# A change to a kernel

A Trainium2 kernel in raw Bass. Each change is traced through the code before it is run; then its result is given, and at the end why.

## The inputs

From the reference program:

~~~python
kernel_name = 'mk_recurrent_d2_jaxref_r8_859c8b'
~~~

The reference program's inputs, by name, type and shape:

~~~text
L0_attn_x: float32 [2, 1024, 256]
L0_attn_Wqk: float32 [256, 256]
L0_attn_bqk: float32 [256]
L0_attn_Wv: float32 [256, 256]
L0_attn_bv: float32 [256]
L0_attn_Wu: float32 [256, 256]
L0_attn_bu: float32 [256]
L0_attn_Wo: float32 [256, 256]
L0_attn_bo: float32 [256]
L0_attn_ln_g: float32 [256]
L0_attn_ln_b: float32 [256]
L0_ffn_norm_w: float32 [256]
L0_ffn_gate_w: float32 [32, 256]
L0_ffn_w13: float32 [32, 256, 256]
L0_ffn_w2: float32 [32, 128, 256]
L0_ffn_shared_gate_w: float32 [256, 128]
L0_ffn_shared_up_w: float32 [256, 128]
L0_ffn_shared_down_w: float32 [128, 256]
L1_attn_W_xproj: float32 [160, 256]
L1_attn_W_dt: float32 [256, 128]
L1_attn_b_dt: float32 [256]
L1_attn_A_log: float32 [256, 16]
L1_attn_D_param: float32 [256]
L1_ffn_sw1: float32 [341, 256]
L1_ffn_sw2: float32 [256, 341]
L1_ffn_sw3: float32 [341, 256]
L1_ffn_ew1: float32 [8, 341, 256]
L1_ffn_ew2: float32 [8, 256, 341]
L1_ffn_ew3: float32 [8, 341, 256]
L1_ffn_wr: float32 [8, 256]
~~~

## The kernel

This version passes the check below. Parts that the changes do not touch are left out, as marked.

~~~python
from contextlib import ExitStack
import concourse.bass as bass
from concourse import mybir
F32 = mybir.dt.float32
BF16 = mybir.dt.bfloat16
I32 = mybir.dt.int32
U32 = mybir.dt.uint32
ALU = mybir.AluOpType
ACT = mybir.ActivationFunctionType
AX_X = mybir.AxisListType.X
P = 128
D = 256
KD = D // P
BATCH, SEQ = 2, 1024
TOK = BATCH * SEQ
NT = TOK // P
# ... lines 17 to 26 left out
EPS_LN = 1e-5
EPS_RMS = 1e-6
# ... lines 29 to 43 left out
def later(t, k):
    assert isinstance(t, int) or t.min_val >= k, (t.min_val, k)
    return not isinstance(t, int) or t >= k
def pipeline(eng, n, unroll, *stages, pause=None):
    peel = 1 if min(lead for lead, _ in stages) >= 0 else 2
    def step(i, c):
        for lead, f in stages:
            if not isinstance(i, int) or 0 <= i + lead < n:
                f(i + lead, (c + lead) % unroll)
    for i in range(-max(lead for lead, _ in stages), peel * unroll):
        step(i, i)
    last = n - unroll
    cut = pause[0] // unroll if pause else peel
    for lo, hi in ((peel, cut), (cut, last // unroll)):
        if hi > lo:
            with eng.Fori(lo, hi, 1) as block:
                for c in range(unroll):
                    step(block * unroll + c, c)
        if pause and lo == peel:
            pause[1]()
    for i in range(last, n - min(lead for lead, _ in stages)):
        step(i, i)
def two_layers(nc, x, w_qvu, b_qvu, w_o, rows4, gate0, moe0, moe1, w_xproj, w_dt, per_channel, wr, out):
# ... lines 67 to 69 left out
    with ExitStack() as ctx:
        def sb(name, shape, dt=F32):
            return ctx.enter_context(nc.sbuf_tensor(name, shape, dt))
        def sem(name):
            return ctx.enter_context(nc.semaphore(name))
        class Area:
            def __init__(self, tensor, at=0):
                self.tensor, self.at = tensor, at
            def take(self, *shape, dt=F32, parts=P):
                n = 1
                for s in shape:
                    n *= s
                floats = n if dt in (F32, I32, U32) else n // 2
                v = self.tensor[0:parts, self.at:self.at + floats]
                self.at += floats
                if dt != F32:
                    v = v.bitcast(dt)
                if len(shape) == 2:
                    v = v.rearrange("p (a b) -> p a b", a=shape[0])
                if len(shape) == 3:
                    v = v.rearrange("p (a b c) -> p a b c", a=shape[0], b=shape[1])
                return v
        W = sb("W", [P, SLOTS0 * WIDTH0])
        X = sb("X", [P, NT, D])
        AR_H = sb("AR_H", [P, NT * D])
        AR_T = sb("AR_T", [P, NT * D])
        AR_U = sb("AR_U", [P, NT * D])
        R = sb("R", [P, 6144])
        H = AR_H[:, :].rearrange("p (t d) -> p t d", t=NT)
        U = AR_U[:, :].rearrange("p (t d) -> p t d", t=NT)
        XT = AR_T[:, :].rearrange("p (k n) -> p k n", k=KD)
        DELTA = AR_H[:, :].rearrange("p (k n) -> p k n", k=KD)
        DU = AR_U[:, :].rearrange("p (k n) -> p k n", k=KD)
        MB_SIZE = 1024 + 512 + 2 * H1P + 2 * 3 * P + 1024
        MB = Area(sb("MB", [P, MB_SIZE]))
        ROWS = MB.take(4, D)
        ROWS_T = MB.take(2, D)
        HID = MB.take(2, H1P)
        HID_T = MB.take(2, 3 * P)
        OUTS = MB.take(4, D)
        MC = Area(MB.tensor)
        DIAG = MC.take(2, K0 * P)
        BASE = MC.take(2, D)
        XN1_S = MC.take(4, D)
        TOP1 = MC.take(NT, 8)
        TOP1_ID = MC.take(NT, 8, dt=U32)
        TOP1_IDF = MC.take(NT, 8)
# ... lines 117 to 123 stand in the diff
        BELOW = CO.take(P, dt=BF16)
        ONES = CO.take(P, dt=BF16)
        PICK = CO.take(2 * N_STATE, dt=BF16)
        IOTA_E = CO.take(E0)
        IOTA_T = CO.take(R0)
        STEPS = CO.take(NT)
        WEIGHT = CO.take(NT, K0)
        SLOT_IN = CO.take(K0, NT, dt=I32)
        SLOT_OUT = CO.take(K0, NT, dt=I32)
        W_AT = CO.take(TILES0 + 4, dt=I32)
        STAT = CO.take(4, 6)
        AGGR = CO.take(4, 2)
        MEAN_VAR = CO.take(NT, 2)
        RSTD = CO.take(NT)
        TOTAL = CO.take(NT)
        RRMS = CO.take(NT)
# ... lines 140 to 150 stand in the diff
        GATE0 = RA.take(KD, E0)
        B_QVU = RA.take(3 * D)
        ROW4 = RA.take(4, D)
        B_O, LN_G, LN_B, NORM_W = (ROW4[:, i, :] for i in range(4))
        TOP = RA.take(NT, 8)
        TOP_ID = RA.take(NT, 8, dt=U32)
        TOP_IDF = RA.take(NT, 8)
        XN_S = RA.take(2, D)
        H_S = RA.take(2, D)
        HT_S = RA.take(2, D)
        SMALL = RA.take(5, E0)
        assert RA.at <= 6144
        RC = Area(R)
        GOT = RC.take(4, K0 + 1, D)
        TANH = RC.take(2, D)
        XT1_S = RC.take(2, D)
        assert RC.at <= 6144
        RS = Area(R)
        C_SB = RS.take(2, SEQ)
        DA = RS.take(2, SEQ)
        Z = RS.take(2, SEQ)
        RD = Area(R)
        DELTA_R = RD.take(TOK)
        BC = RD.take(TOK)
        BC_HI = RD.take(TOK, dt=BF16)
        assert RD.at <= 6144
        WA = Area(W, LATE0 * WIDTH0)
        XT_S = WA.take(2, D)
        PRE = WA.take(2, 3 * D)
        ELU = WA.take(2, D)
        TH = WA.take(2, 2 * D)
        Q_S = WA.take(2, D)
        V_S = WA.take(2, D)
        QT_S = WA.take(2, D)
        Z_S = WA.take(2, D)
# ... lines 186 to 191 stand in the diff
        W_DT = WB.take(D)
        W_XP = WB.take(KD, RANK + 96)
        WR = WB.take(KD, E1)
        BC3 = WB.take(TOK, dt=BF16)
        assert WB.at <= SLOTS0 * WIDTH0
        PS = ctx.enter_context(nc.psum_tensor("PS", [P, 8, 512], F32))
        MIX_BANKS = ({"rows": (0, 5), "up": (1, 2), "hid": 3, "outs": (4, 6)},
                     {"rows": (0, 0), "up": (1, 1), "hid": 3, "outs": (4, 4)})
        O_BANKS = (0, 1, 6, 7)
# ... lines 201 to 207 stand in the diff
        rows_copied, h_stored = sem("rows_copied"), sem("h_stored")
        v_step = sem("v_step")
        h_ready, turned0, evac0, logits0 = sem("h_ready"), sem("turned0"), sem("evac0"), sem("logits0")
        st_a, st_b, st_c, xn_s_done = sem("st_a"), sem("st_b"), sem("st_c"), sem("xn_s_done")
        class Routing:
            def __init__(self, n):
                self.top, self.top_id = sem(f"top{n}"), sem(f"top_id{n}")
                self.diff, self.exps = sem(f"diff{n}"), sem(f"exps{n}")
                self.mask, self.ranks = sem(f"mask{n}"), sem(f"ranks{n}")
                self.slots, self.experts = sem(f"slots{n}"), sem(f"experts{n}")
                self.scattered = sem(f"scattered{n}")
        r0, r1 = Routing(0), Routing(1)
        xt_staged, qvu_ready, pre_ready, th_ready = sem("xt_staged"), sem("qvu_ready"), sem("pre_ready"), sem("th_ready")
        pre_done, elu_step, qv_ready = sem("pre_done"), sem("elu_step"), sem("qv_ready")
        kv_added, q_turned, qt_saved, kv_ready = sem("kv_added"), sem("q_turned"), sem("qt_saved"), sem("kv_ready")
        qt_staged, o_ready, z_step, z_ready = sem("qt_staged"), sem("o_ready"), sem("z_step"), sem("z_ready")
        z_turned, zt_ready, wo_done, s_ready = sem("z_turned"), sem("zt_ready"), sem("wo_done"), sem("s_ready")
        o_sums, o_stats, o_dev = sem("o_sums"), sem("o_stats"), sem("o_dev")
        class Mixture:
            def __init__(self, n):
# ... lines 228 to 233 left out
                self.half = sem(f"m{n}_half")
# ... lines 235 to 248 left out
                if n == 0:
                    self.base = sem("c0_base")
                    self.xn = sem("c0_xn")
                    self.turned = sem("c0_turned")
                    self.xt = sem("c0_xt")
                    self.logits = sem("c0_logits")
                else:
                    self.y_staged = sem("c1_y_staged")
                    self.y_rows = sem("c1_y_rows")
        c0, c1 = Combine(0), Combine(1)
        w1_loaded, small1_loaded, xn1_stored, out_stored = sem("w1_loaded"), sem("small1_loaded"), sem("xn1_stored"), sem("out_stored")
        xz_ready, dr_ready, bc_copied, bc_step, bc3_ready = sem("xz_ready"), sem("dr_ready"), sem("bc_copied"), sem("bc_step"), sem("bc3_ready")
        dl_psum, dl_exp, dl_max, dl_ln, dl_step, du_ready = sem("dl_psum"), sem("dl_exp"), sem("dl_max"), sem("dl_ln"), sem("dl_step"), sem("du_ready")
        a_exp, a_ready, act_step = sem("a_exp"), sem("a_ready"), sem("act_step")
        c_spread, b_spread, c_copied, da_ready = sem("c_spread"), sem("b_spread"), sem("c_copied"), sem("da_ready")
        bu_ready, scanned, hc_ready, y_added = sem("bu_ready"), sem("scanned"), sem("hc_ready"), sem("y_added")
        block = ctx.enter_context(nc.Block())
        def tiles_of(dram, t, n):
# ... lines 267 to 273 stand in the diff
            sp.dma_start(B_QVU, b_qvu[None, :].broadcast_to([P, 3 * D])).then_inc(attn_w_loaded, 16)
            sp.dma_start(W_O, w_o).then_inc(attn_w_loaded, 16)
            sp.wait_ge(zero_ready, 1)
            for j in range(R0 // 4):
                sp.dma_start(tiles_of(rows0, NT + 4 * j, 4), OUTS).then_inc(zero_filled, 16)
            sp.dma_start(W[:, 0:LATE0 * WIDTH0], moe0[:, 0:LATE0 * WIDTH0]).then_inc(w0_loaded, 16)
            sp.wait_ge(rows_copied, NT)
            sp.dma_start(tiles_of(rows0, 0, NT), H).then_inc(h_stored, 16)
            sp.wait_ge(s_ready, NT)
            def load_w0(first, n):
                at = bass.ds(first * WIDTH0, n * WIDTH0)
                sp.dma_start(W[:, at], moe0[:, at]).then_inc(w0_late, 16)
            def run_mixture(m, rows, outs, tiles, first_ready, routed_ready, between):
                def load(t, c):
                    if later(t, 4):
                        sp.wait_ge(m.turned, t - 2)
                    sp.dma_start(ROWS[:, c:c + 2, :], tiles_of(rows, t, 2)).then_inc(m.loaded[c // 2], 16)
# ... lines 291 to 314 left out
            def combine(c, outs, between):
                for i in range(4):
                    sp.dma_start(GOT[:, i, 0, :], outs[i * P:(i + 1) * P, :]).then_inc(c.shared[i], 16)
                with sp.Fori(1, NT // 4, 1) as b:
                    between(b)
                    for i in range(4):
                        sp.wait_ge(c.acc, 4 * b + (i - 3))
                        sp.dma_start(GOT[:, i, 0, :], outs[bass.ds((4 * b + i) * P, P), :]).then_inc(c.shared[i], 16)
            def load_w1(slot):
                at = bass.ds(slot * WIDTH1, WIDTH1)
                sp.dma_start(W[:, at], moe1[:, at]).then_inc(w1_loaded, 16)
# ... lines 326 to 337 left out
            assert late_slots % 2 == 0
# ... lines 339 to 365 left out
            for g in range(4):
                sp.wait_ge(c1.x, 4 * g + 4)
                sp.dma_start(out[:, 4 * g:4 * g + 4, :], X[:, 4 * g:4 * g + 4, :]).then_inc(out_stored, 16)
            sp.wait_ge(out_stored, 64)
        @block.gpsimd
        def _(pool):
# ... lines 372 to 377 left out
            pool.memset(EPS_COL, EPS_LN)
# ... lines 379 to 400 left out
            pool.iota(STEPS, pattern=[[P, NT]], base=0, channel_multiplier=0,
                      allow_small_or_imprecise_dtypes=True).then_inc(consts_ready, 1)
            def keep_h(t, c):
                pool.wait_ge(h_ready, t + 1)
                pool.wait_ge(consts_ready, 1)
                pool.tensor_copy(H[:, bass.ds(t, 1), :], H_S[:, c:c + 1, :]).then_inc(rows_copied, 1)
            pipeline(pool, NT, 2, (0, keep_h))
            def scatter(src, rows, choices, tiles, done):
                for t in range(NT):
                    for k in range(choices):
                        pool.indirect_dma_start(
                            out=rows, out_offset=bass.IndirectOffsetOnAxis(ap=SLOT_IN[:, k, t:t + 1], axis=0),
# ... lines 413 to 416 left out
            pool.wait_ge(rows_copied, NT)
            scatter(H, rows0, K0, TILES0, r0.scattered)
            def gather(c, outs, choices):
                for t in range(NT):
# ... lines 421 to 423 left out
                    for k in range(choices):
                        pool.indirect_dma_start(
                            out=GOT[:, i, 1 + k, :], out_offset=None, in_=outs,
                            in_offset=bass.IndirectOffsetOnAxis(ap=SLOT_OUT[:, k, t:t + 1], axis=0)).then_inc(c.got[i], 16)
# ... lines 428 to 433 left out
            def times_c(u, c):
                pool.wait_ge(scanned, u + 1)
                pool.wait_ge(c_copied, u + 2 - c % 2)
                pool.tensor_tensor(Z[:, c % 2, :], Z[:, c % 2, :], C_SB[:, c // 2, :], ALU.mult).then_inc(hc_ready, 1)
            pipeline(pool, UNITS, 4, (0, times_c))
# ... lines 439 to 472 left out
        def _(act):
            def save_t(t, c):
                act.wait_ge(turned0, t + 1)
# ... lines 476 to 478 left out
                act.copy(XT[:, :, bass.ds(t * P, P)],
                         PS[:, c, 0:D].rearrange("p (k n) -> p k n", k=KD)).then_inc(evac0, 1)
            pipeline(act, NT, 2, (0, save_t))
# ... lines 482 to 485 left out
            half = NT // BATCH
            def stage_xt(t, c):
                if later(t, 2):
                    act.wait_ge(qvu_ready, t - 1)
                act.wait_ge(evac0, NT)
                act.copy(XT_S[:, c, :].rearrange("p (k n) -> p k n", k=KD),
                         XT[:, :, bass.ds(t * P, P)]).then_inc(xt_staged, 1)
            def tables(t, c):
                act.wait_ge(pre_ready, t + 1)
                if later(t, 2):
                    act.wait_ge(qv_ready, t - 1)
                act.activation(TH[:, c, :], PRE[:, c, D:3 * D], ACT.Tanh, scale=0.5)
                act.activation(ELU[:, c, :], ELU[:, c, :], ACT.Exp).then_inc(th_ready, 1)
            def save_qt(t, c):
                act.wait_ge(q_turned, t + 1)
                act.wait_ge(xt_staged, t + 1)
                act.wait_ge(evac0, NT)
                act.copy(XT[:, :, bass.ds(t * P, P)],
# ... lines 504 to 510 stand in the diff
                act.wait_ge(qt_saved, NT)
                act.copy(QT_S[:, c % 2, :].rearrange("p (k n) -> p k n", k=KD),
                         XT[:, :, bass.ds(t * P, P)]).then_inc(qt_staged, 1)
            def copy_zt(t, c):
                act.wait_ge(z_turned, t + 1)
                if later(t, 2):
                    act.wait_ge(wo_done, t - 1)
                act.copy(ZT_S[:, c % 2, :], PS[:, 2 + c % 2, 0:D]).then_inc(zt_ready, 1)
            def deviation(t, c):
                act.wait_ge(o_stats, t + 1)
                act.activation(STAT[:, 2 + c % 2, 2:3], STAT[:, 2 + c % 2, 1:2], ACT.Sqrt, bias=EPS_COL).then_inc(o_dev, 1)
            pipeline(act, NT, 4, (3, stage_qt), (1, deviation), (0, copy_zt))
            rows_t, tanh, hid_t = mixture_scalar(act, m0, I0, 1, P)
            pipeline(act, TILES0, UNROLL, (2, rows_t), (1, tanh), (0, hid_t))
            def tanh_acc(cm, t, c):
                act.wait_ge(cm.acc, t + 1)
                if later(t, 2):
                    act.wait_ge(cm.x, t - 1)
                act.activation(TANH[:, c % 2, :], PS[:, SUM_BANK + c, 0:D], ACT.Tanh, scale=0.5).then_inc(cm.tanh, 1)
            def diagonals(cm, m, t, i, choices, tiles):
                act.wait_ge(consts_ready, 1)
# ... lines 532 to 538 left out
            def save_xt1(t, i):
# ... lines 540 to 543 left out
                act.copy(XT[:, :, bass.ds(t * P, P)],
                         PS[:, i, 0:D].rearrange("p (k n) -> p k n", k=KD)).then_inc(c0.xt, 1)
            pipeline(act, NT, 4, (2, lambda t, c: diagonals(c0, m0, t, c % 2, K0, TILES0)),
# ... lines 547 to 572 left out
            def decay(u, c):
# ... lines 574 to 578 left out
                act.activation(DA[:, c % 2, :], DELTA[:, c % 2, (c // 2) * SEQ:(c // 2 + 1) * SEQ], ACT.Exp,
                               scale=A_NEG[:, c % 2, bass.ds(n, 1)]).then_inc(da_ready, 1)
            rows_t, tanh, hid_t = mixture_scalar(act, m1, H1P, 3, HB)
            copy_outs = mixture_outs(act, m1)
            pipeline(act, TILES1, UNROLL, (2, rows_t), (1, decay), (1, tanh), (0, hid_t), (2, copy_c), (-1, copy_outs))
# ... lines 584 to 586 left out
            def stage_y(t, i):
# ... lines 588 to 590 left out
                act.copy(XT1_S[:, i, :].rearrange("p (k n) -> p k n", k=KD),
                         XT[:, :, bass.ds(t * P, P)]).then_inc(c1.y_staged, 1)
            pipeline(act, NT, 4, (2, lambda t, c: diagonals(c1, m1, t, c % 2, K1, TILES1)),
                     (2, lambda t, c: stage_y(t, c % 2)), (0, lambda t, c: tanh_acc(c1, t, c)))
        def mixture_vector(dve, m, up, scale_cols):
            bank = MIX_BANKS[m is m1]
            def gate(t, c):
                dve.wait_ge(m.tanh, t + 1)
                hid = HID[:, c % 2, 0:scale_cols]
                dve.scalar_tensor_tensor(out=hid, in0=hid, scalar=1.0, in1=PS[:, bank["up"][c % 2], 0:scale_cols],
                                         op0=ALU.add, op1=ALU.mult).then_inc(m.half, 1)
                dve.wait_ge(m.half, t + 1)
                dve.tensor_tensor(hid, hid, up(c), ALU.mult).then_inc(m.gated, 1)
            return gate
        @block.vector
        def _(dve):
            steps = [0]
            def link(ins):
# ... lines 609 to 616 stand in the diff
                    n[0] += 1
                    ins.then_inc(sem, 1)
                    dve.wait_ge(consts_ready, 1)
                    dve.wait_ge(sem, start + n[0])
                return then, n
            def rsqrt(then, y, v, tmp):
                then(dve.tensor_scalar(y.bitcast(I32), v.bitcast(I32), 1, None, ALU.logical_shift_right))
                then(dve.tensor_scalar(y.bitcast(I32), y.bitcast(I32), -1.0, float(0x5f3759df), ALU.mult, ALU.add))
                for _ in range(3):
                    then(dve.tensor_tensor(tmp, y, y, ALU.mult))
                    then(dve.tensor_tensor(tmp, tmp, v, ALU.mult))
                    then(dve.tensor_scalar(tmp, tmp, -0.5, 1.5, ALU.mult, ALU.add))
# ... lines 629 to 667 stand in the diff
                def pick(t):
                    dve.max(top[:, t, :], logits[:, t * experts:(t + 1) * experts]).then_inc(r.top, 1)
                    dve.wait_ge(r.top, t + 1)
                    dve.max_index(top_id[:, t, :], top[:, t, :],
                                  logits[:, t * experts:(t + 1) * experts]).then_inc(r.top_id, 1)
                for t in range(NT):
                    pick(t)
                dve.wait_ge(r.top_id, NT)
                a = Area(*area)
                chosen = a.take(choices, NT, experts)
                slot = a.take(NT, experts)
                cut = a.take(NT, experts)
                mask = cut.rearrange("p t e -> p (t e)")[:, 0:NT * experts // 2].bitcast(BF16)
                w = WEIGHT[:, :, 0:choices]
                dve.tensor_tensor(w, top[:, :, 0:choices], top[:, :, 0:1].broadcast_to([P, NT, choices]),
                                  ALU.subtract).then_inc(r.diff, 1)
                link(dve.tensor_copy(top_idf, top_id))
# ... lines 685 to 687 left out
                link(last)
                mask3 = mask.rearrange("p (t e) -> p t e", e=experts)
                if choices == 4:
                    dve.tensor_tensor(slot, chosen[:, 0, :, :], chosen[:, 1, :, :], ALU.add)
                    last = dve.tensor_tensor(cut, chosen[:, 2, :, :], chosen[:, 3, :, :], ALU.add)
                    link(last)
                    link(dve.tensor_tensor(slot, slot, cut, ALU.add))
                    dve.tensor_copy(mask3, slot).then_inc(r.mask, 1)
                else:
                    dve.tensor_tensor(mask3, chosen[:, 0, :, :], chosen[:, 1, :, :], ALU.add).then_inc(r.mask, 1)
                dve.wait_ge(r.exps, 1)
                total = small[:, 0, 0:NT] if experts >= NT else TOTAL
                link(dve.tensor_reduce(total, w, AX_X, ALU.add))
                link(dve.reciprocal(total, total))
                link(dve.tensor_scalar(total, total, 0.5, None, ALU.mult))
                link(dve.tensor_tensor(w, w, total[:, :, None].broadcast_to([P, NT, choices]), ALU.mult))
# ... lines 704 to 706 left out
                link(dve.tensor_scalar(counts, count, float(cap), None, ALU.min))
                above = slot.rearrange("p t e -> p (t e)")[:, 0:experts * most].rearrange("p (e m) -> p e m", m=most)
                link(dve.tensor_tensor(above, counts[:, :, None].broadcast_to([P, experts, most]),
                                       STEPS[:, None, 0:most].broadcast_to([P, experts, most]), ALU.is_gt))
                link(dve.tensor_reduce(tiles, above, AX_X, ALU.add))
                link(dve.memset(ones, 1.0))
                link(dve.tensor_tensor_scan(ends, ones, tiles, 0.0, ALU.mult, ALU.add))
                link(dve.tensor_tensor(start, ends, tiles, ALU.subtract))
                link(dve.tensor_scalar(start, start, float(P), float(TOK), ALU.mult, ALU.add))
                rank3 = rank.rearrange("p (t e) -> p t e", e=experts)
                if cap < TOK:
                    link(dve.tensor_scalar(cut, rank3, float(cap - 1), DROPPED, ALU.is_gt, ALU.mult))
                    link(dve.scalar_tensor_tensor(out=slot, in0=rank3, scalar=float(cap - 1), in1=cut,
                                                  op0=ALU.min, op1=ALU.add))
                    link(dve.tensor_tensor(slot, slot, start[:, None, :].broadcast_to([P, NT, experts]), ALU.add))
                else:
                    link(dve.tensor_tensor(slot, rank3, start[:, None, :].broadcast_to([P, NT, experts]), ALU.add))
                for k in range(choices):
                    last = dve.tensor_tensor(chosen[:, k, :, :], chosen[:, k, :, :], slot, ALU.mult)
                link(last)
# ... lines 727 to 729 left out
                link(dve.tensor_reduce(mine, chosen, AX_X, ALU.add))
                if cap < TOK:
                    dve.tensor_scalar(over, mine, DROPPED, -DROPPED, ALU.is_ge, ALU.mult)
                    link(dve.tensor_copy(SLOT_IN[:, 0:choices, :], mine))
                    link(dve.tensor_tensor(mine, mine, over, ALU.add))
                    link(dve.tensor_copy(SLOT_OUT[:, 0:choices, :], mine))
                else:
                    dve.tensor_copy(SLOT_IN[:, 0:choices, :], mine)
                    link(dve.tensor_copy(SLOT_OUT[:, 0:choices, :], mine))
                b = Area(*area)
# ... lines 740 to 744 left out
                link(dve.tensor_reduce(which, past, AX_X, ALU.add))
                link(dve.tensor_scalar(which, which, float(experts - 1), 1.0, ALU.min, ALU.add))
                dve.tensor_scalar(W_AT[0:1, 1 + NT:1 + NT + routed], which, float(width), None, ALU.mult).then_inc(r.experts, 1)
            dve.wait_ge(consts_ready, 1)
            routing(r0, PS[:, 7, :], logits0, E0, K0, CAP0, R0, TOP, TOP_ID, TOP_IDF, SMALL, (W, RT0),
                    PS[:, 6, :], PS[:, 5, 0:E0], WIDTH0)
            dve.wait_ge(attn_w_loaded, 48)
            dve.wait_ge(r0.experts, 1)
            def bias_qvu(t, c):
                dve.wait_ge(qvu_ready, t + 1)
                if later(t, 2):
                    dve.wait_ge(qv_ready, t - 1)
                for lo, hi, bank in ((0, 2 * D, 0), (2 * D, 3 * D, 1)):
                    last = dve.tensor_tensor(PRE[:, c, lo:hi], PS[:, 2 * c + bank, 0:hi - lo], B_QVU[:, lo:hi], ALU.add)
                last.then_inc(pre_done, 1)
                dve.wait_ge(pre_done, t + 1)
                dve.tensor_scalar(ELU[:, c, :], PRE[:, c, 0:D], 0.0, None, ALU.min).then_inc(pre_ready, 1)
            def make_qvu(t, c):
                dve.wait_ge(th_ready, t + 1)
                if later(t, 2):
                    dve.wait_ge(kv_added, t - 1)
                dve.scalar_tensor_tensor(out=Q_S[:, c, :], in0=PRE[:, c, 0:D], scalar=0.0, in1=ELU[:, c, :],
                                         op0=ALU.max, op1=ALU.add).then_inc(elu_step, 1)
                dve.scalar_tensor_tensor(out=V_S[:, c, :], in0=TH[:, c, 0:D], scalar=1.0, in1=PRE[:, c, D:2 * D],
                                         op0=ALU.add, op1=ALU.mult)
                dve.scalar_tensor_tensor(out=U[:, t, :], in0=TH[:, c, D:2 * D], scalar=1.0, in1=PRE[:, c, 2 * D:3 * D],
                                         op0=ALU.add, op1=ALU.mult)
                dve.wait_ge(elu_step, t + 1)
                dve.tensor_scalar(Q_S[:, c, :], Q_S[:, c, :], -1.0, None, ALU.add).then_inc(qv_ready, 1)
                if isinstance(t, int) and t % (NT // BATCH) == NT // BATCH - 1:
                    keep_heads(t // (NT // BATCH))
            def keep_heads(b):
                dve.wait_ge(kv_added, (b + 1) * NT // BATCH)
                for k in range(KD):
                    last = dve.tensor_tensor(KV[:, b * KD + k, :], PS[:, 4 + k, 0:P], BLOCKS, ALU.mult)
                last.then_inc(kv_ready, 1)
# ... lines 781 to 787 stand in the diff
                if later(t, 2):
                    dve.wait_ge(z_turned, t - 1)
                dve.scalar_tensor_tensor(out=Z_S[:, c % 2, :], in0=PS[:, O_BANKS[c], 0:D], scalar=STAT[:, 2 + c % 2, 0:1],
                                         in1=LN_G, op0=ALU.subtract, op1=ALU.mult).then_inc(z_step, 1)
            def sums_o(t, c):
                dve.wait_ge(o_ready, t + 1)
                dve.bn_stats(STAT[:, c % 2, :], PS[:, O_BANKS[c], 0:D]).then_inc(o_sums, 1)
            def scale(t, c):
                dve.wait_ge(z_step, 3 * t + 2)
                dve.scalar_tensor_tensor(out=Z_S[:, c % 2, :], in0=Z_S[:, c % 2, :], scalar=STAT[:, 2 + c % 2, 2:3],
                                         in1=LN_B, op0=ALU.mult, op1=ALU.add).then_inc(z_step, 1)
            def stats_o(t, c):
                dve.wait_ge(consts_ready, 1)
                dve.wait_ge(o_sums, t + 1)
                dve.bn_aggr(STAT[:, 2 + c % 2, 0:2], STAT[:, c % 2, :]).then_inc(o_stats, 1)
            def times_u(t, c):
                dve.wait_ge(z_step, 3 * t + 3)
                dve.scalar_tensor_tensor(out=Z_S[:, c % 2, :], in0=Z_S[:, c % 2, :], scalar=0.5, in1=U[:, t, :],
                                         op0=ALU.mult, op1=ALU.mult).then_inc(z_ready, 1)
            def make_s(t, c):
                dve.wait_ge(wo_done, t + 1)
                dve.wait_ge(z_ready, t + 1)
                dve.tensor_tensor(U[:, t, :], PS[:, 4 + c % 2, 0:D], B_O, ALU.add).then_inc(s_ready, 1)
            pipeline(dve, NT, 4, (0, centre), (1, sums_o), (0, scale), (1, stats_o), (0, times_u), (-2, make_s))
# ... lines 812 to 814 left out
            pipeline(dve, TILES0, UNROLL, (1, gate), (-1, copy_outs))
            xn_again = sem("xn_again")
            def base0(t, c):
# ... lines 818 to 822 left out
                dve.tensor_scalar(BASE[:, c % 2, :], X[:, t, :], MEAN_VAR[:, t, 0:1], RSTD[:, bass.ds(t, 1)],
                                  ALU.subtract, ALU.mult).then_inc(xn_again, 1)
                dve.wait_ge(c0.shared[c], 4 * t - 4 * c + 16)
                dve.wait_ge(xn_again, t + 1)
                dve.scalar_tensor_tensor(out=BASE[:, c % 2, :], in0=GOT[:, c, 0, :], scalar=0.5, in1=BASE[:, c % 2, :],
                                         op0=ALU.mult, op1=ALU.add).then_inc(c0.base, 1)
            gated, sg_done = sem("gated"), sem("sg_done")
            def new_x(cm, t, c, s, gated, sg_done):
                i = c % 2
                dve.wait_ge(cm.tanh, t + 1)
                dve.scalar_tensor_tensor(out=TANH[:, i, :], in0=TANH[:, i, :], scalar=1.0, in1=PS[:, SUM_BANK + c, 0:D],
                                         op0=ALU.add, op1=ALU.mult).then_inc(gated, 1)
# ... lines 835 to 837 left out
                dve.scalar_tensor_tensor(out=X[:, t, :], in0=TANH[:, i, :], scalar=0.5, in1=X[:, t, :],
                                         op0=ALU.mult, op1=ALU.add).then_inc(cm.x, 1)
            xn1_made, n1, n1_sums = sem("xn1_made"), sem("n1"), sem("n1_sums")
            GROUP_STEPS = 1 + 1 + 14 + 1
            def norm1(t, i):
                if i % 4 != 3:
                    return
                first = t - 3
                then, n = chain(n1, first // 4 * GROUP_STEPS)
                dve.wait_ge(consts_ready, 1)
                dve.wait_ge(c0.x, t + 1)
                for j in range(4):
                    last = dve.bn_stats(STAT[:, j, :], X[:, first + j, :])
                last.then_inc(n1_sums, 4)
                dve.wait_ge(consts_ready, 1)
                dve.wait_ge(n1_sums, t + 1)
                for j in range(4):
# ... lines 855 to 863 stand in the diff
                    if later(u, 4):
                        dve.wait_ge(c0.turned, u - 3)
                    else:
                        dve.wait_ge(m0.down, TILES0)
                        dve.wait_ge(m0.stored[0], 4 * TILES0)
                    dve.tensor_scalar(XN1_S[:, j, :], X[:, u, :], MEAN_VAR[:, u, 0:1], RSTD[:, bass.ds(u, 1)],
                                      ALU.subtract, ALU.mult).then_inc(xn1_made, 1)
                    dve.wait_ge(xn1_made, u + 1)
                    move(XN1[:, u, :], XN1_S[:, j, :]).then_inc(c0.xn, 1)
            pipeline(dve, NT, 4, (2, base0),
                     (0, lambda t, c: new_x(c0, t, c, lambda t, c: dve.tensor_tensor(
                         TANH[:, c % 2, :], TANH[:, c % 2, :], U[:, t, :], ALU.mult), gated, sg_done)),
                     (0, norm1))
            dve.wait_ge(a_exp, 1)
            dve.tensor_scalar(A_NEG, A_NEG, -1.0, None, ALU.mult).then_inc(a_ready, 1)
            routing(r1, PS[:, 7, :], c0.logits, E1, K1, TOK, R1, TOP1, TOP1_ID, TOP1_IDF, SMALL1, (MB.tensor, RT1),
                    PS[:, 6, 0:NT * E1], PS[:, 5, 0:E1], WIDTH1)
            for q in range(3):
                if q == 0:
                    dve.wait_ge(dr_ready, 4)
                link(dve.tensor_copy(BC_HI[0:96, :], BC[0:96, :]))
                part = BC3[32 * q:32 * q + 32, :]
                ins = dve.tensor_copy(part, BC_HI[32 * q:32 * q + 32, :])
                if q < 2:
                    link(dve.tensor_tensor(BC[0:96, :], BC[0:96, :], BC_HI[0:96, :], ALU.subtract))
                else:
                    ins.then_inc(bc3_ready, 1)
            for k in range(KD):
                for j in range(4):
                    n = 4 * k + j
                    dve.wait_ge(dl_psum, n + 1)
                    dve.tensor_scalar(DELTA[:, k, 512 * j:512 * j + 512], PS[:, 4 + n % 4, :], B_DT[:, k:k + 1], 0.0,
                                      ALU.add, ALU.max).then_inc(dl_max, 1)
            for k in range(KD):
                dve.wait_ge(dl_exp, 4 * (k + 1))
                dve.tensor_scalar(DU[:, k, :], DU[:, k, :], 1.0, None, ALU.add).then_inc(dl_step, 1)
            for k in range(KD):
                dve.wait_ge(dl_ln, k + 1)
                link(dve.tensor_tensor(DELTA[:, k, :], DELTA[:, k, :], DU[:, k, :], ALU.add))
                link(dve.tensor_tensor(DU[:, k, :], DELTA[:, k, :], XT[:, k, :], ALU.mult))
                ins = dve.tensor_scalar(XT[:, k, :], XT[:, k, :], D_SKIP[:, k:k + 1], None, ALU.mult)
            ins.then_inc(du_ready, 1)
            dve.wait_ge(du_ready, 1)
            def input_b(u, c):
# ... lines 908 to 911 left out
                dve.tensor_tensor(Z[:, c % 2, :].rearrange("p (a b) -> p a b", a=2),
                                  DU[:, c % 2, lo:lo + SEQ].rearrange("p (a b) -> p a b", a=2),
                                  PS[:, B_BANK:B_BANK + 2, :], ALU.mult).then_inc(bu_ready, 1)
            def scan(u, c):
                dve.wait_ge(da_ready, u + 1)
                dve.wait_ge(bu_ready, u + 1)
                dve.tensor_tensor_scan(Z[:, c % 2, :], DA[:, c % 2, :], Z[:, c % 2, :], 0.0,
                                       ALU.mult, ALU.add).then_inc(scanned, 1)
            def add_y(u, c):
# ... lines 921 to 924 left out
                dve.tensor_tensor(y, y, Z[:, c % 2, :], ALU.add).then_inc(y_added, 1)
            gate = mixture_vector(dve, m1, lambda c: PS[:, 2, 0:H1P], H1P)
            pipeline(dve, TILES1, UNROLL, (-2, add_y), (0, input_b), (0, scan), (1, gate))
# ... lines 928 to 934 left out
            def s1(t, c):
                dve.wait_ge(c1.y_rows, t + 1)
                return dve.tensor_tensor(TANH[:, c % 2, :], TANH[:, c % 2, :], PS[:, Y_BANKS[c], 0:D], ALU.mult)
            pipeline(dve, NT, 4, (0, lambda t, c: new_x(c1, t, c, s1, gated1, sg1_done)))
        def mixture_tensor(pe, m, hidden, blocks, part, width, banks):
# ... lines 940 to 949 left out
            at = {}
            def load(first, n):
                return nc.values_load_multi_w_load_instructions(
                    W_AT[0:1, bass.ds(first + 1, n)], engines=[mybir.EngineType.PE], min_val=0,
                    max_val=(slots - 1) * width, skip_runtime_bounds_check_because="VectorE keeps the table in range")[1]
            def table(t, c):
                if not isinstance(t, int) and c == 0:
                    at.clear()
                    for j, value in enumerate(load(t - 1, UNROLL + 2)):
                        at[j - 1] = value
            def offset(t, step):
                if not isinstance(t, int):
                    return at[step]
                if t not in at:
                    n = min(UNROLL, (TILES0 if m is m0 else TILES1) - t)
                    for j, value in enumerate(load(t, n)):
                        at[t + j] = value
                return at[t]
            def up(t, c):
                e = offset(t, c or UNROLL)
                pe.wait_ge(m.rows_t, t + 1)
                if m is m0:
                    if later(t, 2):
                        pe.wait_ge(m.gated, t - 1)
                    for k in range(KD):
                        last = pe.matmul(PS[:, 1 + c % 2, 0:2 * hidden], ROWS_T[:, c % 2, k * P:(k + 1) * P],
                                         W[:, bass.ds(e + 2 * k * hidden, 2 * hidden)], start=(k == 0), stop=(k == KD - 1))
                else:
                    if later(t, 1):
                        pe.wait_ge(m.gated, t)
                    for half in range(2):
                        for k in range(KD):
                            last = pe.matmul(PS[:, 1 + half, 0:hidden], ROWS_T[:, c % 2, k * P:(k + 1) * P],
                                             W[:, bass.ds(e + (2 * k + half) * hidden, hidden)],
# ... lines 984 to 992 left out
            def down(t, c):
# ... lines 994 to 997 left out
                for k in range(blocks):
                    last = pe.matmul(PS[:, bank["outs"][c % 2], 0:D], HID_T[0:part, c % 2, k * P:(k + 1) * P],
                                     W[0:part, bass.ds(e + KD * 2 * hidden + k * D, D)],
# ... lines 1001 to 1004 left out
        def _(pe):
            pe.wait_ge(consts_ready, 1)
            def turn0(t, c):
                pe.wait_ge(h_ready, t + 1)
                if later(t, 2):
                    pe.wait_ge(evac0, t - 1)
                for i, rows in enumerate((XN_S, H_S)):
# ... lines 1012 to 1014 left out
                last.then_inc(turned0, 1)
            def logits(t, c):
                pe.wait_ge(evac0, t + 1)
                for k in range(KD):
                    last = pe.matmul(PS[:, 7, bass.ds(t * E0, E0)], HT_S[:, c, k * P:(k + 1) * P], GATE0[:, k, :],
                                     start=(k == 0), stop=(k == KD - 1))
                last.then_inc(logits0, 1)
            pe.wait_ge(small_loaded, 32)
            pipeline(pe, NT, 2, (1, turn0), (0, logits))
            def ranks(r, area, experts, choices, rank, count):
                a = Area(*area)
# ... lines 1026 to 1039 left out
            pe.wait_ge(attn_w_loaded, 48)
# ... lines 1041 to 1050 left out
            half = NT // BATCH
            def add_kv(t, c):
# ... lines 1053 to 1057 left out
                if isinstance(t, int) and t == half:
# ... lines 1059 to 1062 left out
                for k in range(KD):
                    last = pe.matmul(PS[:, 4 + k, 0:P], Q_S[:, c, k * P:(k + 1) * P], V_S[:, c, k * P:(k + 1) * P],
                                     start=(isinstance(t, int) and t % half == 0),
                                     stop=(isinstance(t, int) and t % half == half - 1), skip_group_check=True)
                last.then_inc(kv_added, 1)
            for b in range(BATCH):
                pipeline(pe, half, 2, (2, lambda t, c: qvu(t + b * half, c)), (0, lambda t, c: add_kv(t + b * half, c)))
            pe.wait_ge(kv_ready, 2)
            def out_heads(t, c):
# ... lines 1072 to 1074 left out
                for k in range(KD):
                    last = pe.matmul(PS[:, O_BANKS[c], k * P:(k + 1) * P], QT_S[:, c % 2, k * P:(k + 1) * P],
                                     KV[:, t // half * KD + k, :], start=True, stop=True)
# ... lines 1078 to 1093 left out
            pipeline(pe, NT, 4, (2, out_heads), (0, turn_z), (-1, out_proj))
# ... lines 1095 to 1100 left out
            pipeline(pe, TILES0, UNROLL, (0, table), (2, turn), (1, up), (0, turn_hidden), (-1, down),
# ... lines 1102 to 1128 left out
            def logits1(t, c):
                pe.wait_ge(c0.xt, t + 1)
                for k in range(KD):
                    last = pe.matmul(PS[:, 7, bass.ds(t * E1, E1)], XT1_S[:, c % 2, k * P:(k + 1) * P], WR[:, k, :],
                                     start=(k == 0), stop=(k == KD - 1))
                last.then_inc(c0.logits, 1)
            pipeline(pe, NT, 4, (0, lambda t, c: sum_rows(c0, t, c, K0)), (-4, turn1), (-5, logits1))
# ... lines 1136 to 1160 left out
            def spread(row, part, bank):
                return pe.matmul(PS[:, bank, :], PICK[0:96, bass.ds(row, 1)].broadcast_to([96, P]),
# ... lines 1163 to 1176 left out
            pipeline(pe, TILES1, UNROLL, (0, table), (2, turn), (1, up), (1, spread_b), (0, turn_hidden), (2, spread_c),
# ... lines 1178 to 1189 left out
            pipeline(pe, NT, 4, (1, turn_y), (0, lambda t, c: sum_rows(c1, t, c, K1)))
# ... lines 1191 to 1240 left out
~~~

## The check

Each version is built for the chip and then run in the instruction-level simulator with its race detector on. The run must end, and the outputs must be finite and agree with the reference within bounds. A version can fail by a data race, a semaphore race, a deadlock, NaN or inf, wrong values, a read of memory that it has not written, or a refusal by the build. The simulator fills memory that was never written with NaN and refuses most reads of bytes that still belong to an earlier tile. The race detector takes semaphore waits and drains, with what follows from them, as order. Queue order serves between TensorE's matmuls and transposes, except in the row-tile case below; on another engine it does not order a compute instruction's write after an earlier compute instruction's read, whatever the distance. It also counts as data races, when nothing orders them, two engines on one PSUM bank and 32-partition quadrant, reads included; two matmuls from different row tiles of one tiling mode into one bank and quadrant; and two Pool instructions in which different Q7 cores both read or both write the same 16 partitions, the cores being counted from each operand's start partition. A wait on an engine's compute instruction covers its earlier compute instructions. Most reads of SBUF or PSUM bytes last written under another tensor's name are refused, padding included.

## Change 1, to the kernel above

~~~diff
--- before.py
+++ after.py
@@ -117,7 +117,8 @@
         SMALL1 = MC.take(5, E1)
         RT1 = MC.at
         assert RT1 + 4 * NT * E1 <= MB_SIZE
-        CO = Area(sb("CO", [P, 1138 + P]))
+        CO_SIZE = 1266
+        CO = Area(sb("CO", [P, CO_SIZE]))
         IDENT = CO.take(P)
         HALF = CO.take(P)
         BLOCKS = CO.take(P)
@@ -140,11 +141,11 @@
         A_NEG = CO.take(KD, N_STATE)
         B_DT = CO.take(KD)
         D_SKIP = CO.take(KD)
-        VARS = CO.take(2, 4)
-        ROOTS = CO.take(2, 4)
-        PRODS = CO.take(2, 4)
+        VARS = CO.take(4)
+        ROOTS = CO.take(4)
+        PRODS = CO.take(4)
         EPS_COL = CO.take(1)
-        assert CO.at <= 1138 + P
+        assert CO.at <= CO_SIZE
         RA = Area(R)
         W_QVU = RA.take(KD, 3 * D)
         W_O = RA.take(KD, D)
@@ -186,6 +187,10 @@
         ZT_S = WA.take(2, D)
         KV = WA.take(BATCH * KD, P)
         RT0 = WA.at
+        STATS_X = WA.take(NT, 6)
+        VARS_X = WA.take(2, NT)
+        ROOTS_X = WA.take(2, NT)
+        PRODS_X = WA.take(2, NT)
         assert RT0 + R0 * (E0 + 1) <= SLOTS0 * WIDTH0
         WB = Area(W, SLOTS1 * WIDTH1)
         XN1 = WB.take(NT, D)
@@ -201,7 +206,7 @@
         SUM_BANK = 2
         Y_BANKS = (0, 1, 6, 7)
         C_BANK, B_BANK = 5, 6
-        x_loaded, small_loaded, attn_w_loaded = sem("x_loaded"), sem("small_loaded"), sem("attn_w_loaded")
+        x_loaded, small_loaded, attn_w_loaded = [sem(f"x_loaded{g}") for g in range(4)], sem("small_loaded"), sem("attn_w_loaded")
         w0_loaded, w0_late = sem("w0_loaded"), sem("w0_late")
         zero_ready, zero_filled = sem("zero_ready"), sem("zero_filled")
         consts_ready, consts_cleared = sem("consts_ready"), sem("consts_cleared")
@@ -267,7 +272,8 @@
             return dram[bass.ds(t * P, n * P), :].rearrange("(j p) d -> p j d", p=P)
         @block.sync
         def _(sp):
-            sp.dma_start(X[:, :, :], x).then_inc(x_loaded, 16)
+            for g in range(4):
+                sp.dma_start(X[:, 4 * g:4 * g + 4, :], x[:, 4 * g:4 * g + 4, :]).then_inc(x_loaded[g], 16)
             sp.dma_start(ROW4, rows4[None, :, :].broadcast_to([P, 4, D])).then_inc(small_loaded, 16)
             sp.dma_start(GATE0, gate0).then_inc(small_loaded, 16)
             sp.dma_start(W_QVU, w_qvu).then_inc(attn_w_loaded, 16)
@@ -504,7 +510,7 @@
                          PS[:, 6 + c, 0:D].rearrange("p (k n) -> p k n", k=KD)).then_inc(qt_saved, 1)
             for b in range(BATCH):
                 pipeline(act, half, 2, (2, lambda t, c: stage_xt(t + b * half, c)),
-                         (1, lambda t, c: tables(t + b * half, c)), (0, lambda t, c: save_qt(t + b * half, c)))
+                         (0, lambda t, c: save_qt(t + b * half, c)), (2, lambda t, c: tables(t + b * half, c)))
             def stage_qt(t, c):
                 if later(t, 2):
                     act.wait_ge(o_ready, t - 1)
@@ -609,8 +615,6 @@
                 steps[0] += 1
                 ins.then_inc(v_step, 1)
                 dve.wait_ge(v_step, steps[0])
-            dve.wait_ge(x_loaded, 16)
-            dve.wait_ge(small_loaded, 32)
             def chain(sem, start):
                 n = [0]
                 def then(ins):
@@ -629,39 +633,35 @@
                     then(dve.tensor_tensor(y, y, tmp, ALU.mult))
             def move(out, src):
                 return dve.tensor_scalar(out, src, 1.0, None, ALU.mult)
-            NORM_STEPS = 19
-            def norms(g, c):
-                four = bass.ds(4 * g, 4)
-                then, n = chain(st_c, NORM_STEPS * g)
-                for j in range(4):
-                    dve.bn_stats(STAT[:, j, :], X[:, 4 * g + j, :]).then_inc(st_a, 1)
-                dve.wait_ge(consts_ready, 1)
-                dve.wait_ge(st_a, 4 * g + 4)
-                for j in range(4):
-                    dve.bn_aggr(AGGR[:, j, :], STAT[:, j, :]).then_inc(st_b, 1)
-                dve.wait_ge(st_b, 4 * g + 4)
-                move(MEAN_VAR[:, four, :], AGGR)
-                var = AGGR[:, :, 1]
-                then(dve.tensor_scalar(VARS[:, 0, :], var, EPS_LN, None, ALU.add))
-                then(dve.reciprocal(PRODS[:, 0, :], VARS[:, 0, :]))
-                then(dve.tensor_tensor(VARS[:, 1, :], PRODS[:, 0, :], var, ALU.mult))
-                then(dve.tensor_scalar(VARS[:, 1, :], VARS[:, 1, :], EPS_RMS, None, ALU.add))
-                rsqrt(then, ROOTS, VARS, PRODS)
-                move(RSTD[:, four], ROOTS[:, 0, :])
-                then(move(RRMS[:, four], ROOTS[:, 1, :]))
-                assert n[0] == NORM_STEPS
-                for j in range(4):
-                    t = 4 * g + j
-                    if later(t, 2):
-                        dve.wait_ge(turned0, t - 1)
-                        dve.wait_ge(rows_copied, t - 1)
-                    dve.tensor_scalar(XN_S[:, j % 2, :], X[:, t, :], MEAN_VAR[:, t, 0:1], RSTD[:, bass.ds(t, 1)],
-                                      ALU.subtract, ALU.mult).then_inc(xn_s_done, 1)
-                    dve.wait_ge(xn_s_done, t + 1)
-                    dve.scalar_tensor_tensor(out=H_S[:, j % 2, :], in0=XN_S[:, j % 2, :], scalar=RRMS[:, bass.ds(t, 1)],
-                                             in1=NORM_W, op0=ALU.mult, op1=ALU.mult).then_inc(h_ready, 1)
-            for g in range(NT // 4):
-                norms(g, 0)
+            for t in range(NT):
+                if t % 4 == 0:
+                    dve.wait_ge(x_loaded[t // 4], 16)
+                dve.bn_stats(STATS_X[:, t, :], X[:, t, :]).then_inc(st_a, 1)
+            for t in range(NT):
+                dve.wait_ge(st_a, t + 1)
+                last = dve.bn_aggr(MEAN_VAR[:, t, :], STATS_X[:, t, :])
+            link(last)
+            var = MEAN_VAR[:, :, 1]
+            link(dve.tensor_scalar(VARS_X[:, 0, :], var, EPS_LN, None, ALU.add))
+            link(dve.reciprocal(PRODS_X[:, 0, :], VARS_X[:, 0, :]))
+            link(dve.tensor_tensor(VARS_X[:, 1, :], PRODS_X[:, 0, :], var, ALU.mult))
+            link(dve.tensor_scalar(VARS_X[:, 1, :], VARS_X[:, 1, :], EPS_RMS, None, ALU.add))
+            rsqrt(link, ROOTS_X, VARS_X, PRODS_X)
+            dve.tensor_copy(RSTD, ROOTS_X[:, 0, :])
+            link(dve.tensor_copy(RRMS, ROOTS_X[:, 1, :]))
+            dve.wait_ge(small_loaded, 32)
+            def rows_xn(t, c):
+                if later(t, 2):
+                    dve.wait_ge(turned0, t - 1)
+                dve.tensor_scalar(XN_S[:, c, :], X[:, t, :], MEAN_VAR[:, t, 0:1], RSTD[:, bass.ds(t, 1)],
+                                  ALU.subtract, ALU.mult).then_inc(xn_s_done, 1)
+            def rows_h(t, c):
+                if later(t, 2):
+                    dve.wait_ge(rows_copied, t - 1)
+                dve.wait_ge(xn_s_done, t + 1)
+                dve.scalar_tensor_tensor(out=H_S[:, c, :], in0=XN_S[:, c, :], scalar=RRMS[:, bass.ds(t, 1)],
+                                         in1=NORM_W, op0=ALU.mult, op1=ALU.mult).then_inc(h_ready, 1)
+            pipeline(dve, NT, 2, (1, rows_xn), (0, rows_h))
             def routing(r, logits, logits_ready, experts, choices, cap, routed, top, top_id, top_idf, small, area,
                         rank, count, width):
                 dve.wait_ge(logits_ready, NT)
@@ -781,7 +781,7 @@
             half = NT // BATCH
             for b in range(BATCH):
                 pipeline(dve, half, 2, (0, lambda t, c: make_qvu(t + b * half, c)),
-                         (1, lambda t, c: bias_qvu(t + b * half, c)))
+                         (2, lambda t, c: bias_qvu(t + b * half, c)))
             def centre(t, c):
                 dve.wait_ge(o_dev, t + 1)
                 dve.reciprocal(STAT[:, 2 + c % 2, 2:3], STAT[:, 2 + c % 2, 2:3]).then_inc(z_step, 1)
@@ -855,9 +855,9 @@
                     last = dve.bn_aggr(AGGR[:, j, :], STAT[:, j, :])
                 then(last)
                 move(MEAN_VAR[:, bass.ds(first, 4), :], AGGR)
-                then(dve.tensor_scalar(VARS[:, 0, :], AGGR[:, :, 1], EPS_LN, None, ALU.add))
-                rsqrt(then, ROOTS[:, 0, :], VARS[:, 0, :], PRODS[:, 0, :])
-                then(move(RSTD[:, bass.ds(first, 4)], ROOTS[:, 0, :]))
+                then(dve.tensor_scalar(VARS, AGGR[:, :, 1], EPS_LN, None, ALU.add))
+                rsqrt(then, ROOTS, VARS, PRODS)
+                then(move(RSTD[:, bass.ds(first, 4)], ROOTS))
                 assert n[0] == GROUP_STEPS
                 for j in range(4):
                     u = first + j
~~~

### Trace

1. The hunks, in the diff's order.
- `CO_SIZE = 1266` replaces `1138 + P`, the same number.
- `VARS`, `ROOTS` and `PRODS` shrink from `[P,2,4]` to `[P,4]`.
- `STATS_X` (96 floats) and `VARS_X`, `ROOTS_X`, `PRODS_X` (32 each) are taken from `W` just after `RT0`.
- `x_loaded` becomes a list of four semaphores.
- The load of `X` becomes four DMAs of four tiles.
- On ScalarE, `save_qt` (lead 0) now stands before `tables`, whose lead goes from 1 to 2.
- The two initial vector waits go.
- `norms` is replaced by batched statistics and a pipeline of `rows_xn` (lead 1) and `rows_h` (lead 0), unroll 2.
- `bias_qvu` goes from lead 1 to lead 2.
- `norm1` uses the flat `VARS`, `ROOTS` and `PRODS`.

2. Space and shapes. `CO` loses 3 × 4 floats and keeps its bound. In `W` the new views span `RT0` to `RT0+192`. `routing` takes `chosen` first at the same place, K0·NT·E0 floats. With four choices (the branch `choices == 4` exists, and K0 is the larger count) that is 64·E0, and the routing scratch goes on past it, so 192 floats fit inside once E0 is 3 or more. `norm1` now passes `[P,4]` for `VARS`, for `AGGR[:, :, 1]` and for `ROOTS`. Its steps number 1 + 1 + (2 + 3·4) + 1 = 17, equal to `GROUP_STEPS`.

3. The loads. DMA g writes tiles 4g to 4g+3 and adds 16 to its own `x_loaded[g]`. The vector loop waits on `x_loaded[t // 4]` at t = 0, 4, 8, 12. The Trainium skill's DMA page says the full 16 means all data landed, and that two DMAs sharing a semaphore may fool a wait. One semaphore per DMA avoids that. Every printed access to `X` follows on VectorE or behind its semaphores. Whether an unseen line names `x_loaded` cannot be read from the printed text.

4. Statistics. `bn_stats` for t increments `st_a`; `bn_aggr` waits `st_a >= t + 1`, so t = 0 waits 1, t = 8 waits 9 and t = 15 waits 16. `link(last)` waits on the last aggregate and covers the fifteen before it. `var` is a stride-2 `[P,16]` view, read after that link. `VARS_X[:, 0]`, `PRODS_X[:, 0]` and `VARS_X[:, 1]` are written one after another under `link`, and `rsqrt(link, ...)` writes both rows of `ROOTS_X` and `PRODS_X` before reading them. The copy to `RSTD` has no wait of its own, but the following `link(dve.tensor_copy(RRMS, ...))` covers it. `steps[0]` counts in Python outside any dynamic loop, so the counts hold. The arithmetic is the old one over 16 columns.

5. Does losing `consts_ready` expose anything? The new code writes `MEAN_VAR`, `RSTD` and `RRMS` in `CO` without that wait. A Pool write to those bytes would clash. The printed Pool writes are to `EPS_COL` and `STEPS`; lines 379 to 400 are left out and cannot be checked. The statistics read no Pool constant, since the epsilons are immediates. The next printed constant, `STEPS`, comes after `dve.wait_ge(consts_ready, 1)` before `routing`. On the printed lines no clash is shown.

6. Reuse of the scratch. `routing` overwrites the new views in `W`. Their last readers are the two copies, both finished by the link on `RRMS`. The early weight load covers `0:LATE0*WIDTH0` while `WA` starts at `LATE0*WIDTH0`. The late loads come after `s_ready >= NT`. All of it is the one tensor `W`, so no foreign name is read.

7. The row pipeline, by hand. `peel` is 1. Step -1: xn(0). Step 0: xn(1), h(0). Step 1: xn(2), h(1). The dynamic loop runs blocks 1 to 6, i = 2 to 13, and the tail is i = 14, 15, where xn(16) is skipped. `later(t, 2)` sees minimum values 3 for `rows_xn` and 2 for `rows_h`, so its assertion holds.

xn(2) overwrites `XN_S[0]`, read by TensorE's turn0(0) and by h(0) on VectorE. It waits `turned0 >= 1`. That turn waited on `h_ready >= 1`, which h(0) gives, so both reads are over. h(2) overwrites `H_S[0]`, read by turn0(0) and keep_h(0); xn(2)'s wait stands earlier on VectorE, and h(2) itself waits `rows_copied >= 1`. At a middle trip xn(9) waits `turned0 >= 8`, which needs h(7), issued before it. At the end xn(15) needs turn0(13) and so h(13), also earlier. No wait points forward. `NORM_W` is read after `small_loaded >= 32`. `X[:, t, :]`, `MEAN_VAR[:, t, 0:1]` and `RSTD[:, bass.ds(t, 1)]` with a loop variable are the operand forms of `base0`.

8. Attention with lead 2: does a slot get overwritten early? The order on VectorE is make(i), bias(i+2), on ScalarE stage(i+2), save_qt(i), tables(i+2), on TensorE qvu(i+2), add_kv(i). bias(2) writes `PRE[0]` and `ELU[0]` after `qv_ready >= 1`, the last instruction of make(0). make(0) waited on `th_ready >= 1`, so tables(0)'s reads are over too. tables(2) writes `TH[0]` after `qv_ready >= 1` and reads `PRE[0]` after `pre_ready >= 3`. Two slots suffice.

9. Deadlock in that ring? At i = -2 and -1: stage(0), qvu(0), bias(0), tables(0), then the same for 1. At i = 0: stage(2) needs `qvu_ready >= 1`, met; make(0) needs tables(0), done; add_kv(0) needs make(0) and raises `q_turned`; save_qt(0) waits on that; bias(2) needs qvu(2) and make(0); tables(2) needs bias(2). make(2) waits for tables(2), which stands behind save_qt(0), which needs only make(0). The graph runs forward. The exact waits of `qvu` and `add_kv` are left out; a buffer wait on iteration i's predecessors of two tiles earlier stays satisfied.

10. The batch seam. `half` is 8, so the dynamic loop has i = 2 to 5 and lead 2 reaches 7, in range. The tail i = 6, 7 skips bias(8) and bias(9). make(7) is an integer trip, calls `keep_heads(0)` and waits `kv_added >= 8`, which add_kv(7) gives after make(7) has raised `qv_ready` to 8. Batch 1 begins with stage(8), which waits `qvu_ready >= 7`, then bias(8), which waits `qv_ready >= 7`, then tables(9), which waits `qv_ready >= 8`: all met by batch 0. In the last trips, save_qt(14) and save_qt(15) wait only for the turns of their own tiles.

11. Weighing. No fault appears on the printed lines. The remaining doubt is a hidden Pool clear over `MEAN_VAR` or `RSTD`, or a hidden use of `x_loaded`. The riskiest new access is xn(t+2) writing `XN_S[c]` over the slot that h(t) and turn0(t) read, closed by `dve.wait_ge(turned0, t - 1)` together with `pe.wait_ge(h_ready, t + 1)`. The forecast is that the version should pass.

Verdict before the run: it passes the check (chance of passing: 88 in 100).

### Result

The version passed the check.

## Why change 1 passed

A near version failed with a semaphore race:

~~~text
SemaphoreRace: DVE (I-2667) waits for semaphore $100 x_loaded >= 16, which can be met by SP (I-52) (incremented it to 16) and also by SP (I-55) (incremented it to 64): on hardware the wait may pass after either.
~~~

From that version to this one:

~~~diff
--- before.py
+++ after.py
@@ -207,5 +207,5 @@
         Y_BANKS = (0, 1, 6, 7)
         C_BANK, B_BANK = 5, 6
-        x_loaded, small_loaded, attn_w_loaded = sem("x_loaded"), sem("small_loaded"), sem("attn_w_loaded")
+        x_loaded, small_loaded, attn_w_loaded = [sem(f"x_loaded{g}") for g in range(4)], sem("small_loaded"), sem("attn_w_loaded")
         w0_loaded, w0_late = sem("w0_loaded"), sem("w0_late")
         zero_ready, zero_filled = sem("zero_ready"), sem("zero_filled")
@@ -274,5 +274,5 @@
         def _(sp):
             for g in range(4):
-                sp.dma_start(X[:, 4 * g:4 * g + 4, :], x[:, 4 * g:4 * g + 4, :]).then_inc(x_loaded, 16)
+                sp.dma_start(X[:, 4 * g:4 * g + 4, :], x[:, 4 * g:4 * g + 4, :]).then_inc(x_loaded[g], 16)
             sp.dma_start(ROW4, rows4[None, :, :].broadcast_to([P, 4, D])).then_inc(small_loaded, 16)
             sp.dma_start(GATE0, gate0).then_inc(small_loaded, 16)
@@ -636,5 +636,5 @@
             for t in range(NT):
                 if t % 4 == 0:
-                    dve.wait_ge(x_loaded, 16 * (t // 4 + 1))
+                    dve.wait_ge(x_loaded[t // 4], 16)
                 dve.bn_stats(STATS_X[:, t, :], X[:, t, :]).then_inc(st_a, 1)
             for t in range(NT):
~~~

The change splits one load of `X` into four DMAs, and VectorE starts `bn_stats` on each four-tile group before the rest need have landed. That is where it could most easily have broken. Each DMA now increments its own semaphore, `.then_inc(x_loaded[g], 16)`, and `dve.wait_ge(x_loaded[t // 4], 16)` at t = 0, 4, 8 and 12 asks for the full count of the one DMA that fills its group.

The near version put all four DMAs on one `x_loaded` and waited for 16, 32, 48 and 64. Its message names the wait for 16, which SP (I-52) can meet and also SP (I-55), which brought it to 64. These are likely the first and last of the four loads.

The rule is behind the message: a wait must not be satisfiable by an increment that it did not count and that is ordered neither after the wait nor after the increments that it counted. The Trainium skill's DMA page gives the hardware ground: engines finish independently, so another DMA's partial increments can fill the count before the awaited data has landed. It asks for one semaphore per in-flight slot.

The other reuse risks close too. `XN_S` is guarded by `dve.wait_ge(turned0, t - 1)`, and the two-slot `PRE`, `ELU` and `TH` by the waits on `qv_ready`.

The trace in hindsight. The forecast was right. Step 3 decided it, naming the shared-semaphore hazard and the cure that the near run bears out.

Step 5 says "The printed Pool writes are to EPS_COL and STEPS"; `keep_h` also writes `H`, `times_c` writes `Z`, and the gather writes `GOT`, none of them in `CO`.

Step 9 says save_qt(0) "needs only make(0)", and step 10 that the last ones "wait only for the turns of their own tiles". `save_qt` also waits `xt_staged` for t + 1 and `evac0` for NT, both met earlier.

That `add_kv` "raises `q_turned`" (step 9), K0 being four (step 2) and the absence of a hidden Pool clear or `x_loaded` use rested on left-out lines. The pass settles those last two doubts for the simulator.

To carry over. When one load is split into several DMAs in flight so that a consumer can start early, check that each wait is for the full count of its own DMA or DMAs, on a semaphore that no uncounted increment raises unless it is ordered after the wait or after the counted increments.
